# Eight neighbour-sum passes of a graph network over dense adjacency blocks

A Trainium2 kernel in raw Bass, and a series of changes to it. Each change is traced through the code, then its result is given.

pool scatters the edges into a slot table, and for each of 14 units of 448 node columns pe multiplies one-hot matrices from dve into adjacency blocks. act copies these blocks to fp16 in `A16`, sp stores them to `Ad`, and pe uses them at once for the pass 0 sums `AGG` and the counts `CNT`. Later passes load the stored blocks through ring slots and multiply them by the fp16 halves `HI` and `LO` of the node features into the seven banks of `AGB`; dve scales the sums into `AT`, and pe applies the layer weights. A flag read by the engines chooses between this path and a gather and scatter path over the edges. Every hand-over between engines is a counted semaphore.

## The inputs

The reference program's inputs, by name, type and shape:

~~~text
x: float32 [6250, 128]
src: int32 [106250]
dst: int32 [106250]
edge_attr_64: float32 [106250, 64]
L0_gnn_W1: float32 [128, 128]
L0_gnn_b1: float32 [128]
L0_gnn_W2: float32 [128, 128]
L0_gnn_b2: float32 [128]
L1_gnn_W1: float32 [128, 128]
L1_gnn_b1: float32 [128]
L1_gnn_W2: float32 [128, 128]
L1_gnn_b2: float32 [128]
L1_gnn_W3: float32 [128, 128]
L1_gnn_b3: float32 [128]
L1_gnn_W4: float32 [128, 128]
L1_gnn_b4: float32 [128]
L2_gnn_Wn: float32 [128, 128]
L2_gnn_bn: float32 [128]
L2_gnn_We: float32 [64, 128]
L2_gnn_be: float32 [128]
L2_gnn_resid: float32 [1, 128]
L3_gnn_W_l0: float32 [128, 128]
L3_gnn_b_l0: float32 [128]
L3_gnn_W_r0: float32 [128, 128]
L3_gnn_W_l1: float32 [128, 128]
L3_gnn_b_l1: float32 [128]
L3_gnn_W_r1: float32 [128, 128]
~~~

## The kernel

This version passes the check below. Parts that the changes do not touch are left out, as marked.

~~~python
import concourse.bass as bass
from concourse import mybir
from contextlib import ExitStack
P = 128
def build(nc, a, out):
    fp32 = mybir.dt.float32
    i32 = mybir.dt.int32
    f16 = mybir.dt.float16
    ALU = mybir.AluOpType
    ACT = mybir.ActivationFunctionType
    AX = mybir.AxisListType.X
    ds = bass.ds
    N, D = a["x"].shape
    E, DE = a["edge_attr_64"].shape
    NB = -(-N // P)
    NP = NB * P
    NTAIL = N - (NB - 1) * P
    J = 17
    GE = P * J
    NG = -(-E // GE)
    PTAIL = (E - (NG - 1) * GE) // J
    assert PTAIL * J == E - (NG - 1) * GE
    NT = NG * J
    PADNODE = NP - 1
    QB = 7
    NQ = NB // QB
    QN = QB * P
    UN = QN // 2
    EPS = 1e-5
    FAR = 1.0e6
    NU = NP // UN
    UH = NU // 2
    SLOTS = 3 * P
    WIN = 256
    MARGIN = 64
    LAG = 2
    G0 = [next(g for g in range(NG + 1) if g == NG or (P * g - MARGIN) // UN >= s) for s in range(NU + 1)]
    G0[0] = 0
    DLO = [UN * u // P for u in range(NU)]
    CENTRE = 14
    RING = 4
    Hd = nc.dram_tensor("h_rows", (NP, D), fp32).ap()
    Gd = nc.dram_tensor("sum_rows", (NP, D), fp32).ap()
    Ed = nc.dram_tensor("attr_rows", (NP, D), fp32).ap()
    dinv_d = nc.dram_tensor("dinv_vec", (NP,), fp32).ap()
    rc_d = nc.dram_tensor("rc_vec", (NP,), fp32).ap()
    cnt_d = nc.dram_tensor("cnt_vec", (NP,), fp32).ap()
    Td = nc.dram_tensor("edge_table", (NU * NB * SLOTS, 2), f16).ap()
    Ad = nc.dram_tensor("adjacency", (2, NB, P, UH * UN), f16).ap()
    PASSES = ["cnt", "attr"] + list(range(8))
    SELF = [0, 1, 2, 3, 4]
    with ExitStack() as ctx:
        def sb(name, shape, dt=fp32):
            return ctx.enter_context(nc.sbuf_tensor(name, shape, dt))
        def sem(name):
            return ctx.enter_context(nc.semaphore(name))
        XN = sb("XN", [P, NP])
        HN = sb("HN", [P, NP])
        HR = sb("HR", [P, NP])
        AGN = sb("AGN", [P, NP])
        AT = sb("AT", [P, NP])
        TB = sb("TB", [P, NP])
        RBW = sb("RBW", [P, NP + 2 * MARGIN])
        RB = RBW[:, MARGIN:MARGIN + NP]
        S5 = sb("S5", [P, UH * UN // 2])
        T1 = sb("T1", [P, QN])
        ST = sb("ST", [P, QB, 6])
        MV = sb("MV", [P, QB, 2])
        VE = sb("VE", [P, QB])
        SD = sb("SD", [P, QB])
        RS = sb("RS", [P, QB])
# ... lines 72 to 77 left out
        WR = AT[:, 0:6 * P].rearrange("p (k f) -> p k f", k=6)
        WT = sb("WT", [P, 6, P])
        WN = sb("WN", [P, 5, P])
        We2 = sb("We2", [P, P])
        BC = sb("BC", [P, 4])
        BR = sb("BR", [P, 7, P])
        CN = sb("CN", [P, NB])
# ... lines 85 to 89 left out
        SQ = sb("SQ", [P, NB])
# ... lines 91 to 96 left out
        HI = AGN[:, 0:NP // 2].bitcast(f16)
        LO = AGN[:, NP // 2:NP].bitcast(f16)
        MX = sb("MX", [P, NQ])
# ... lines 100 to 103 left out
        SC = sb("SC", [P, 9, 2])
# ... lines 105 to 114 left out
        MXE = T1[:, 0:NG]
        NS = dstI[:, :].bitcast(fp32)
        sni = sb("sni", [P, 2, J], i32)
        nsv = sb("nsv", [P, 2, J])
        KEY, BASE, RK, CAP, PAYW, UU, SB = (HR[:, k * NT:(k + 1) * NT] for k in range(7))
        PAY = PAYW.bitcast(f16).rearrange("p (t c) -> p t c", c=2)
        off = [0]
        def carve(cols, shape=None, dt=f16):
            w = cols // (2 if dt == f16 else 1)
            v = TB[:, off[0]:off[0] + w]
            off[0] += w
            return v.bitcast(f16) if dt == f16 else (v.bitcast(dt) if dt != fp32 else v)
        OHK = [[carve(2 * NB) for _ in range(4)] for _ in range(2)]
        OHS = [[carve(P) for _ in range(3)] for _ in range(3)]
        OHD = [[carve(UN) for _ in range(3)] for _ in range(3)]
        A16 = [[carve(UN) for _ in range(3)] for _ in range(2)]
        TAB = [carve(2 * SLOTS) for _ in range(2)]
        SLD = [carve(6 * NB, dt=fp32).rearrange("p (k n) -> p k n", n=NB) for _ in range(2)]
        JK = [carve(2 * NB) for _ in range(4)]
        POS = [carve(4, dt=i32) for _ in range(2)]
        PST = [carve(8).rearrange("p (a c) -> p a c", c=2) for _ in range(2)]
        TI = HN[:, 0:NT].bitcast(i32)
        TF = HN[:, NT:2 * NT]
        TG = HN[:, 2 * NT:3 * NT]
        FILL = HN[:, 3 * NT:3 * NT + NU * NB * SLOTS // P].bitcast(f16)
        AE = [TB[:, k * J * DE:(k + 1) * J * DE] for k in range(2)]
        AHL = [HN[:, k * J * DE:(k + 1) * J * DE].bitcast(f16).rearrange("p (j f) -> p j f", j=J) for k in range(2)]
        OHW = [HN[:, (k + 1) * J * P:(k + 2) * J * P].bitcast(f16).rearrange("p (j f) -> p j f", j=J) for k in range(1)]
        OHW.append(TB[:, J * P:2 * J * P].bitcast(f16).rearrange("p (j f) -> p j f", j=J))
        PS = ctx.enter_context(nc.psum_tensor("PS", [P, 4096], fp32))
        RP = PS[:, 0:1024]
        BP = [PS[:, 512 * (2 + k):512 * (2 + k) + UN] for k in range(3)]
        AGG, CNT = PS[:, 2560:2560 + UN], PS[:, 3072:3072 + UN]
        TP = PS[:, 3584:4096].bitcast(f16)
        CH = PS[:, 3584:4096]
        WTP = PS[:, 2560:2560 + 6 * P]
        AGB = [PS[:, 512 * k:512 * k + UN] for k in range(UH)]
        X, Y, Z = PS[:, 0:1024], PS[:, 1024:2048], PS[:, 2048:3072]
        PB, PC = PS[:, 3072:3072 + P], PS[:, 3584:3584 + P]
# ... lines 154 to 215 left out
        XU = {0: 0, 1: 7}
        YU = {0: 0, 1: 7, 2: 14, 3: 21, 4: 28, 5: 42, 6: 49, 7: 56}
        ZU = {4: 0, 5: 7, 6: 14}
        TU = {0: 0, 1: 7, 2: 14, 3: 21, 4: 28, 5: 35, 6: 42}
        LU = {0: 0, 4: 7, 5: 14, 7: 21}
        MEASURED = [0, 2, 3, 4, 5, 7]
        SMALL = [1, 6]
        EDGES = 8
        CU = {p: (k, (s_c1, s_c2, s_c3, s_c4)) for k, p in enumerate([0, 2, 3, 4, 5, 7])}
        CU[EDGES] = (0, (s_d1, s_d2, s_d3, s_d4))
        def agu(p):
            return 7 * p + (7 if p >= 4 else 0)
        def atu(p):
            return NU * p
        NGS = [G0[s + 1] - G0[s] for s in range(NU)]
        def scat_use(s, b, a_):
            return sum((9, 8)[b] for r in range(min(s, NU)) if a_ < NGS[r])
# ... lines 233 to 239 left out
        def ring(p):
            r = (TB if p == 5 else HR)[:, :].bitcast(f16)
            return [r[:, k * UH * UN:(k + 1) * UH * UN] for k in range(RING)] + [S5[:, :].bitcast(f16)]
# ... lines 243 to 249 left out
        def builds(it):
            return 1 if isinstance(it, int) and it == 16 else 3
        def slots_of(it, a_):
            return 3 if isinstance(it, int) and 3 * it + a_ < 4 else 2
        def half_of(it):
            return it // 2 if isinstance(it, int) else None
        block = ctx.enter_context(nc.Block())
        def tiles(eng, body):
            with eng.Fori(0, NG - 1) as g:
                with eng.Fori(0, J) as j:
                    body(g, j, g * J + j, P)
            with eng.Fori(0, J) as j:
                body(NG - 1, j, (NG - 1) * J + j, PTAIL)
        def rows(t):
            return t.rearrange("(b p) f -> p b f", p=P)
        def blk(t):
            return t[:, :].rearrange("p (b f) -> p b f", f=P)
        flags = {}
        def read_flag(eng, name):
            eng.wait_ge(s_flag, 1)
            flags[name] = eng.value_load(flag[0:1, 0:1], min_val=0, max_val=1)
        @block.sync
        def _(sp):
# ... lines 273 to 292 left out
            sp.dma_start(BR[:, 6, :], a["L2_gnn_resid"][0, :].partition_broadcast(P)).then_inc(s_w, 16)
            for s in range(NU + LAG):
                if 1 <= s <= NU:
                    u = s - 1
                    for b in range(2):
                        for a_ in range(4):
                            sp.wait_ge(s_sct[b][a_], 16 * scat_use(s, b, a_))
                    if u >= 2:
                        sp.wait_ge(s_tt, u - 1)
                    t = Td.rearrange("(u n r) c -> u n (r c)", u=NU, n=NB)[u]
                    for n0, sb0, n in ((0, DLO[u], NB - DLO[u]), (NB - DLO[u], 0, DLO[u])):
                        if n:
# ... lines 305 to 308 left out
                def store(it, b):
                    for a_ in range(builds(it)):
                        n = 3 * it + a_
                        sp.wait_ge(s_ev8, NB * u + n + 1)
                        k = (n + DLO[u]) % NB
                        sp.dma_start(Ad[u // UH][ds(k, 1) if not isinstance(k, int) else slice(k, k + 1), :,
                                                 (u % UH) * UN:(u % UH + 1) * UN].rearrange("o p c -> p (o c)"),
                                     A16[b][a_]).then_inc(s_aw[b][a_], 16)
                iterations(sp, store)
            for b in range(2):
                for a_ in range(3):
                    sp.wait_ge(s_aw[b][a_], 16 * NU * (9 if (b, a_) == (0, 0) else 8))
            read_flag(sp, "sp")
            def tables(p, h, g0):
                sp.dma_start(rows(Hd), h).then_inc(s_tab[p], 16)
                sp.dma_start(rows(Gd), g0).then_inc(s_tab[p], 16)
            flat = [P, NB, P]
            zero = zeros[:, :].unsqueeze(1).to_broadcast(flat)
            def attr_tile(g, j, t, n):
                sp.wait_ge(s_held, t + 1)
                size = GE if n == P else E - (NG - 1) * GE
                sp.dma_start(at[0:n, 0:DE], a["edge_attr_64"][ds(g * GE, size) if n == P else slice(g * GE, E), :]
                             .rearrange("(p j) f -> p j f", j=J)[:, ds(j, 1), :]).then_inc(s_attr, 16)
            def general(p):
                h = blk(XN if p in (0, 6) else HN)
                tables(p, h, h if p in SELF else zero)
                sp.wait_ge(s_sc[p], 16 * NT)
                sp.wait_ge(s_split, 7 * p + 7)
                if p == 4:
                    sp.dma_start(blk(AGN), rows(Ed)).then_inc(s_agn, 16)
                    sp.wait_ge(s_ax, agu(4))
                sp.dma_start(blk(AGN), rows(Gd)).then_inc(s_agn, 16)
                sp.wait_ge(s_agn, 16 * (p + 1 + (p >= 4)))
            with sp.If(flags["sp"]):
                tables("cnt", ones[:, :].unsqueeze(1).to_broadcast(flat), zero)
                sp.wait_ge(s_sc["cnt"], 16 * NT)
                with nc.allow_non_contiguous_dma(reason="one word of each row"):
                    sp.dma_start(CN[:, :], rows(Gd)[:, :, 0]).then_inc(s_cn, 16)
                    sp.wait_ge(s_cn, 16)
                    sp.dma_start(cnt_d.rearrange("(b p) -> p b", p=P), CN[:, :]).then_inc(s_cv, 16)
            with sp.Else():
                sp.wait_ge(s_at, NU)
                sp.dma_start(cnt_d.rearrange("(o n) -> o n", o=1), RB[0:1, :]).then_inc(s_cv, 16)
                sp.sem_inc(s_cn, 16)
            sp.wait_ge(s_cv, 16)
            with nc.allow_non_contiguous_dma(reason="a word of each node"):
                sp.dma_start(CN[:, :], cnt_d.rearrange("(b p) -> p b", p=P)).then_inc(s_cn, 16)
                sp.wait_ge(s_deg, 2)
                sp.dma_start(dinv_d.rearrange("(b p) -> p b", p=P), dinv[:, :]).then_inc(s_dv, 16)
                sp.dma_start(rc_d.rearrange("(b p) -> p b", p=P), rc[:, :]).then_inc(s_dv, 16)
            sp.wait_ge(s_dv, 32)
            sp.dma_start(RB, dinv_d.partition_broadcast(P)).then_inc(s_rb, 16)
            with sp.If(flags["sp"]):
                tables("attr", blk(HN), zero)
                tiles(sp, attr_tile)
                sp.wait_ge(s_sc["attr"], 16 * NT)
                sp.dma_start(Ed[:, :], Gd[:, :]).then_inc(s_dv, 16)
                sp.wait_ge(s_dv, 48)
                general(0)
            def blocks(p):
# ... lines 369 to 392 left out
        def _(pool):
# ... lines 394 to 403 left out
            for p in SMALL:
                g_.memset(SC[:, p, 0:1], 2.0 ** (CENTRE - 2))
                g_.memset(SC[:, p, 1:2], 2.0 ** (2 - CENTRE))
            for s in range(NU):
                g_.memset(TG[:, G0[s] * J:G0[s + 1] * J], float(s))
            pool.drain()
# ... lines 410 to 419 left out
            pool.wait_ge(s_init, 16)
            for s in range(NU):
                def scatter(it, b):
                    n = 17 * s + it + 1
# ... lines 424 to 427 left out
                    for a_ in range(NGS[s]):
                        g_.indirect_dma_start(out=Td[:, :], out_offset=bass.IndirectOffsetOnAxis(ap=POS[b][:, a_:a_ + 1], axis=0),
                                              in_=PST[b][:, a_, :], in_offset=None, bounds_check=NU * NB * SLOTS - 1,
                                              oob_is_err=False).then_inc(s_sct[b][a_], 16)
                iterations(pool, scatter)
            read_flag(pool, "pool")
            def general(p):
                pool.wait_ge(s_tab[p], 32)
                def tile(g, j, t, n):
                    pool.wait_ge(s_stage, NT * PASSES.index(p) + t + 1)
                    pool.sem_inc(s_scrap, 1)
                    g_.indirect_dma_start(out=msg, out_offset=None, in_=Hd[:, :],
                                          in_offset=bass.IndirectOffsetOnAxis(ap=si[:, 0:1], axis=0)).then_inc(s_g[p], 16)
                    g_.indirect_dma_start(out=old, out_offset=None, in_=Gd[:, :],
                                          in_offset=bass.IndirectOffsetOnAxis(ap=di[:, 0:1], axis=0)).then_inc(s_old[p], 16)
                    pool.wait_ge(s_new, NT * PASSES.index(p) + t + 1)
                    pool.sem_inc(s_scrap, 1)
                    g_.indirect_dma_start(out=Gd[:, :], out_offset=bass.IndirectOffsetOnAxis(ap=xi[:, 0:1], axis=0),
                                          in_=new, in_offset=None, bounds_check=NP - 1,
                                          oob_is_err=False).then_inc(s_sc[p], 16)
                tiles(pool, tile)
# ... lines 449 to 456 left out
                def keep(g, k, uses):
                    pool.wait_ge(s_nsg[k], 16 * J * uses)
                    pool.sem_inc(s_scrap, 1)
                    g_.tensor_copy(NS[:, ds(g * J, J)], nsv[:, k, :]).then_inc(s_nsc, 1)
# ... lines 461 to 474 left out
        def _(dve):
            v = nc.vector
            def three(ap):
                return ap.rearrange("p (b f) -> p b f", f=P)
# ... lines 479 to 509 left out
            def measure(p):
                n, (lane, line, one, spread) = CU[p]
                v.tensor_reduce(mx[:, :], MX[:, :], axis=AX, op=ALU.max).then_inc(lane, 1)
                dve.wait_ge(line, n + 1)
                v.tensor_reduce(m1[:, :], CH[0:1, 0:P], axis=AX, op=ALU.max).then_inc(one, 1)
                dve.wait_ge(spread, n + 1)
                v.tensor_scalar(mc[:, :], CH[:, P:P + 1], 1e-30, None, ALU.max)
# ... lines 517 to 538 left out
            for s in range(NU + LAG):
# ... lines 540 to 542 left out
                if u >= 0:
                    dve.wait_ge(s_sld, u + 1)
                def step(it, b):
                    ng = NGS[s] if s < NU else 0
                    nb = builds(it) if u >= 0 else 0
                    n0 = G0[min(s, NU)] * J + it * ng
                    def hot(a_):
                        v.tensor_scalar(OHK[b][a_], iok[:, :, :].rearrange("p a c -> p (a c)"), KEY[:, ds((G0[s] + a_) * J + it, 1)], None,
                                        ALU.is_equal).then_inc(s_oh, 1)
                    if ng:
                        hot(0)
                    for a_ in range(max(ng, nb)):
                        if a_ + 1 < ng:
                            hot(a_ + 1)
                        if a_ < nb:
                            n = NB * u + 3 * it + a_
                            if isinstance(it, int) and 3 * it + a_ == 0:
                                if n:
                                    dve.wait_ge(s_bm, n)
                            elif not (isinstance(n, int) and n <= 2):
                                dve.wait_ge(s_bm, n - 2)
                            for k in range(slots_of(it, a_)):
                                nn = ds(3 * it + a_, 1)
                                v.tensor_scalar(OHS[a_][k], iot[:, 0:P], SLD[u % 2][:, 2 * k, nn], None, ALU.is_equal)
                                last = v.tensor_scalar(OHD[a_][k], iot[:, :], SLD[u % 2][:, 2 * k + 1, nn], None, ALU.is_equal)
                            last.then_inc(s_ohb, 1)
                        if a_ < ng:
                            dve.wait_ge(s_rp, n0 + a_ + 1)
                            t = ds((G0[s] + a_) * J + it, 1)
                            v.scalar_tensor_tensor(out=JK[a_].rearrange("p (a c) -> p a c", a=2), in0=iok[:, :, :], scalar=KEY[:, t],
                                                   in1=RP[:, 64 * s:64 * s + 128].rearrange("p (a c) -> p a c", a=2)[:, :, 0:NB],
                                                   op0=ALU.is_equal, op1=ALU.mult, accum_out=RK[:, t]).then_inc(s_rk, 1)
                    if ng:
                        dve.drain()
                        for a_ in range(ng):
                            use = scat_use(s, b, a_)
                            if isinstance(it, int):
                                if use + it // 2:
                                    dve.wait_ge(s_sct[b][a_], 16 * (use + it // 2))
                            else:
                                dve.wait_ge(s_sct[b][a_], 8 * (it - b) + 16 * use)
                                dve.sem_inc(s_scrap, 1)
                        cols = slice(G0[s], G0[s] + ng)
                        v.tensor_tensor(POS[b][:, 0:ng].unsqueeze(2),
                                        RK.rearrange("p (g j) -> p g j", j=J)[:, cols, ds(it, 1)],
                                        BASE.rearrange("p (g j) -> p g j", j=J)[:, cols, ds(it, 1)], ALU.add).then_inc(s_pos, 1)
# ... lines 589 to 612 left out
            dve.wait_ge(s_f2, 1)
            v.tensor_scalar(flag[:, :], CH[:, 0:1], 0.5, None, ALU.is_gt).then_inc(s_flag, 1)
            read_flag(dve, "dve")
            def general(p):
                def tile(g, j, t, n):
                    m = NT * PASSES.index(p) + t + 1
                    v.tensor_copy(si[:, :], srcI[:, ds(t, 1)])
                    v.tensor_copy(di[:, :], dstI[:, ds(t, 1)])
                    v.tensor_scalar(Dg, ident[:, :], dstF[:, ds(t, 1)], None, ALU.mult).then_inc(s_stage, 1)
                    dve.wait_ge(s_bc, m)
                    v.tensor_scalar(M, PB, dstF[:, ds(t, 1)], None, ALU.is_equal)
                    dve.drain()
                    v.tensor_tensor_reduce(out=ML, in0=M, in1=low, scale=1.0, scalar=0.0,
                                           op0=ALU.mult, op1=ALU.add, accum_out=cl[:, :])
                    dve.drain()
                    v.tensor_scalar(far[:, :], cl[:, :], 0.5, FAR, ALU.is_gt, ALU.mult)
                    dve.drain()
                    dve.wait_ge(s_g[p], 16 * (t + 1))
                    if p == "attr":
                        v.tensor_tensor(xi[:, :], far[:, :], dstF[:, ds(t, 1)], ALU.add)
                        dve.wait_ge(s_attr, 16 * (t + 1))
                        v.tensor_tensor(msg, msg, at, ALU.mult).then_inc(s_m, 1)
                        dve.drain().then_inc(s_held, 1)
                    else:
                        v.tensor_tensor(xi[:, :], far[:, :], dstF[:, ds(t, 1)], ALU.add).then_inc(s_m, 1)
                    dve.wait_ge(s_cmb, m)
                    dve.sem_inc(s_scrap, 1)
                    dve.wait_ge(s_old[p], 16 * (t + 1))
                    v.tensor_tensor(new, PC, old, ALU.add).then_inc(s_new, 1)
                    dve.wait_ge(s_sc[p], 16 * (t + 1))
                    dve.sem_inc(s_scrap, 1)
                tiles(dve, tile)
# ... lines 645 to 672 left out
            def row(k):
                return BR[:, k, :].unsqueeze(1).to_broadcast([P, QB, P])
            def of(t, q):
                return t[:, ds(q * QB, QB)].unsqueeze(2).to_broadcast([P, QB, P])
            def norm(p, q):
# ... lines 678 to 687 left out
                for b in range(QB):
                    last = v.tensor_scalar(XN[:, ds(q * QN + b * P, P)], T1[:, b * P:(b + 1) * P], MV[:, b, 0:1], RS[:, b:b + 1],
                                           ALU.subtract, ALU.mult)
                return last
            def y_full(n):
                dve.drain()
                dve.wait_ge(s_yf, n)
            def biggest(q):
                dve.drain()
                v.tensor_reduce(MX[:, ds(q, 1)], HN[:, ds(q * QN, QN)], axis=AX, op=ALU.max, apply_absolute_value=True)
# ... lines 698 to 760 left out
            def fast_sums(p):
                for h in range(2):
                    dve.wait_ge(s_agg, 2 * (p - 1) + h + 1)
                    for k in range(UH):
                        cols = slice((UH * h + k) * UN, (UH * h + k + 1) * UN)
                        if p in (1, 2, 3, 6, 7):
                            v.scalar_tensor_tensor(out=AT[:, cols], in0=AGB[k], scalar=SC[:, p, 1:2], in1=RB[:, cols],
                                                   op0=ALU.mult, op1=ALU.mult).then_inc(s_at, 1)
                        else:
                            v.tensor_scalar(AT[:, cols], AGB[k], SC[:, p, 1:2], None, ALU.mult).then_inc(s_at, 1)
            def edge_measure():
                def group(g, k, uses):
                    dve.wait_ge(s_ael[k], 16 * uses)
                    v.tensor_reduce(MXE[:, ds(g, 1)], AE[k], axis=AX, op=ALU.max, apply_absolute_value=True).then_inc(s_aem, 1)
                group(0, 0, 1)
                with dve.Fori(0, NG // 2) as i:
                    group(2 * i + 1, 1, i + 1)
                    group(2 * i + 2, 0, i + 2)
                dve.drain()
                v.tensor_reduce(MX[:, :], MXE.rearrange("p (q g) -> p q g", q=NQ), axis=AX, op=ALU.max)
                dve.drain()
                measure(EDGES)
            def edge_sums():
                v.memset(RBW[:, :], 0.0)
                dve.wait_ge(s_nsc, NG)
                dve.drain()
                def add(g, k):
                    dve.wait_ge(s_eam, g + 2)
                    win = RBW[:, ds(P * g, WIN)]
                    v.scalar_tensor_tensor(out=win, in0=CH[:, 0:WIN], scalar=SC[:, EDGES, 1:2], in1=win,
                                           op0=ALU.mult, op1=ALU.add).then_inc(s_eae, 1)
                def group(g, k, uses):
                    e3 = AE[k].rearrange("p (j f) -> p j f", j=J)
                    dve.wait_ge(s_ael[k], uses)
                    v.tensor_tensor(e3, e3, NS[:, ds(g * J, J)].unsqueeze(2).to_broadcast([P, J, DE]), ALU.mult).then_inc(s_aes, 1)
                    if not isinstance(g, int):
                        dve.wait_ge(s_eam, g)
                    for j in range(J):
                        v.tensor_scalar(OHW[k][:, j, :], iot[:, 0:WIN], dstF[:, ds(g * J + j, 1)], None, ALU.is_equal)
                    dve.wait_ge(s_ahi, g + 1)
                    v.scalar_tensor_tensor(out=AHL[k][:, :, DE:2 * DE], in0=e3, scalar=SC[:, EDGES, 0:1], in1=AHL[k][:, :, 0:DE],
                                           op0=ALU.mult, op1=ALU.subtract).then_inc(s_ahl, 1)
                at1 = 16 * (NG // 2)
                group(0, 0, at1 + 16 + 16)
                with dve.Fori(0, (NG - 1) // 4) as i:
                    for m in range(4):
                        g = 4 * i + 1 + m
                        k = (m + 1) % 2
# ... lines 809 to 815 left out
            for p in range(1, 8):
                if p in (1, 6):
                    dve.wait_ge(s_rb, 16 if p == 1 else 32)
                with dve.If(flags["dve"]):
                    general(p)
                    general_sums(p, s_at, 2)
                with dve.Else():
                    if p == 1:
# ... lines 824 to 829 left out
        def _(act):
            c = nc.scalar
            def high(p, source):
                act.wait_ge(s_scale, p + 1)
                with act.Fori(0, NQ) as q:
                    cols = ds(q * QN, QN)
                    c.activation(HI[:, cols], source[:, cols], ACT.Copy, scale=SC[:, p, 0:1]).then_inc(s_hi, 1)
            act.wait_ge(s_key, 1)
            for s in range(NU + LAG):
                u = s - LAG
                if s == 1:
                    high(0, XN)
                def step(it, b):
                    if s < NU:
                        for a_ in range(NGS[s]):
                            use = scat_use(s, b, a_)
                            if isinstance(it, int):
                                if use + it // 2:
                                    act.wait_ge(s_sct[b][a_], 16 * (use + it // 2))
                            else:
                                act.wait_ge(s_sct[b][a_], 8 * (it - b) + 16 * use)
                                act.sem_inc(s_scrap, 1)
                        ng = NGS[s]
                        c.copy(PST[b][:, 0:ng, :],
                               PAY.rearrange("p (g j) c -> p g j c", j=J)[:, G0[s]:G0[s] + ng, ds(it, 1), :].rearrange("p g o c -> p g (o c)")
                               ).then_inc(s_pay, 1)
                    if u < 0:
                        return
                    for a_ in range(builds(it)):
                        n = NB * u + 3 * it + a_
                        if isinstance(it, int) and 3 * it + a_ == 0:
                            if n:
                                act.wait_ge(s_spm, n)
                        elif not isinstance(n, int) or n > 5:
                            act.wait_ge(s_spm, n - 5)
                            act.sem_inc(s_scrap, 1)
                        use = u * (9 if (b, a_) == (0, 0) else 8)
                        if isinstance(it, int):
                            if use + it // 2:
                                act.wait_ge(s_aw[b][a_], 16 * (use + it // 2))
                        else:
                            act.wait_ge(s_aw[b][a_], 8 * (it - b) + 16 * use)
                            act.sem_inc(s_scrap, 1)
                        act.wait_ge(s_bm, n + 1)
                        c.copy(A16[b][a_], BP[a_]).then_inc(s_ev8, 1)
                iterations(act, step)
                if 1 <= s <= NU:
                    w = s - 1
                    if w >= 2:
# ... lines 879 to 881 left out
                if u >= 0:
                    cols = slice(UN * u, UN * (u + 1))
                    act.wait_ge(s_un, u + 1)
                    c.copy(RB[:, cols], CNT)
                    c.activation(AT[:, cols], AGG, ACT.Copy, scale=SC[:, 0, 1:2]).then_inc(s_at, 1)
            read_flag(act, "act")
            act.wait_ge(s_sq, 1)
            c.activation(SQ[:, :], c1[:, :], ACT.Sqrt).then_inc(s_sr, 1)
            def root(n):
                act.wait_ge(s_var, n)
                c.activation(SD[:, :], VE[:, :], ACT.Sqrt).then_inc(s_sd, 1)
            def edge_features(wait_for):
                def load(g, k):
                    full = not isinstance(g, int) or g < NG - 1
                    n = P if full else PTAIL
                    act.dma_start(AE[k][0:n, :], a["edge_attr_64"][ds(g * GE, GE) if full else slice(g * GE, E), :]
                                  .rearrange("(p j) f -> p (j f)", j=J)).then_inc(s_ael[k], 16)
                return load
            for p in range(8):
                if p == 4:
# ... lines 902 to 906 left out
                    with act.Else():
# ... lines 908 to 911 left out
                        def highs(g, k):
                            if not (isinstance(g, int) and g == 0):
                                act.wait_ge(s_eam, g)
                                act.sem_inc(s_scrap, 1)
                            act.wait_ge(s_aes, g + 1)
                            c.activation(AHL[k][:, :, 0:DE], AE[k].rearrange("p (j f) -> p j f", j=J), ACT.Copy,
                                         scale=SC[:, EDGES, 0:1]).then_inc(s_ahi, 1)
                        def refill(g, k):
                            act.wait_ge(s_ahl, g - 1)
                            load(g, k)
# ... lines 922 to 954 left out
                elif p in (2, 3):
                    with act.Fori(0, NQ) as q:
                        act.wait_ge(s_at, atu(p) + 2 * q + 2)
                        cols = ds(q * QN, QN)
                        c.activation(TB[:, cols], AT[:, cols], ACT.Relu, bias=BC[:, p:p + 1]).then_inc(s_tb, 1)
# ... lines 960 to 973 left out
        def _(pe):
            t_ = nc.tensor
            def mm(out_, w, m, start=False):
                return t_.matmul(out_, w, m, start=start, stop=True, skip_group_check=True)
            pe.wait_ge(s_cst, 1)
            z16 = zeros[:, :].bitcast(f16)[:, 0:P]
            for k in range(2):
                mm(PS[:, 512 * k:512 * k + UN], z16, iot[:, :], start=True)
                mm(PS[:, 512 * k + UN:512 * k + 512], z16, iot[:, 0:512 - UN])
            for e in [s_xfree, s_yfree, s_zfree, s_axf, s_eam, s_eae] + s_af:
                pe.sem_inc(e, 1)
            def measured(p):
                n, (lane, line, one, spread) = CU[p]
                pe.wait_ge(lane, n + 1)
                t_.matmul(CH[0:1, 0:P], mx[:, 0:1], ident[:, :], start=True, stop=True).then_inc(line, 1)
                pe.wait_ge(one, n + 1)
                t_.matmul(CH[:, P:P + 1], ones[0:1, :], m1[0:1, 0:1], start=True, stop=True).then_inc(spread, 1)
            for s in range(NU + LAG):
                u = s - LAG
                if s == 1:
                    pe.wait_ge(s_w, 16 * 24)
                    for k in range(6):
                        last = t_.transpose(WTP[:, k * P:(k + 1) * P], WR[:, k, :], ident[:, :])
                    last.then_inc(s_wt, 1)
                    measured(0)
                if u == 0:
                    pe.wait_ge(s_split, NQ)
                def used(n, b, a_, first):
                    k = (n + DLO[u]) % NB
                    cols = ds(k * P, P) if not isinstance(k, int) else slice(k * P, k * P + P)
                    mm(AGG, HI[:, cols], A16[b][a_], start=first)
                    mm(AGG, LO[:, cols], A16[b][a_])
                    mm(CNT, O16[:, :], A16[b][a_], start=first).then_inc(s_spm, 1)
                def step(it, b):
                    ng = NGS[s] if s < NU else 0
                    nb = builds(it) if u >= 0 else 0
                    for a_ in range(max(ng, nb)):
                        t = G0[min(s, NU)] * J + it * ng + a_
                        both = range(2 if s + 1 < NU else 1)
                        if a_ < ng:
                            pe.wait_ge(s_oh, t + 1)
                            for k in both:
                                last = mm(RP[:, 64 * (s + k):64 * (s + k) + NB], Lt[:, :], OHK[b][a_][:, NB * k:NB * k + NB])
                            last.then_inc(s_rp, 1)
                        if a_ < nb:
                            n = 3 * it + a_
                            N_ = NB * u + n
                            first = isinstance(n, int) and n == 0
                            pe.wait_ge(s_ohb, N_ + 1)
                            if not (isinstance(N_, int) and N_ < 3):
                                pe.wait_ge(s_ev8, N_ if first else N_ - 2)
                            for k in range(slots_of(it, a_)):
                                last = mm(BP[a_], OHS[a_][k], OHD[a_][k], start=k == 0)
                            last.then_inc(s_bm, 1)
                            if not first:
                                if isinstance(n, int) and n == 1 and u:
                                    pe.wait_ge(s_at, u)
                                pe.wait_ge(s_ev8, N_)
                                used(n - 1, b if a_ else 1 - b, (a_ - 1) % 3, isinstance(n, int) and n == 1)
                        if a_ < ng:
                            pe.wait_ge(s_rk, t + 1)
                            for k in both:
                                mm(RP[:, 64 * (s + k):64 * (s + k) + NB], Uc[:, :], OHK[b][a_][:, NB * k:NB * k + NB])
                iterations(pe, step)
                if 1 <= s <= NU:
                    w = s - 1
                    pe.wait_ge(s_tabl[w % 2], 16 * sum(2 if DLO[x] else 1 for x in range(w % 2, w + 1, 2)))
# ... lines 1041 to 1043 left out
                    for k in range(3):
                        for c in range(2):
                            q = 64 * (2 * k + c)
                            last = t_.transpose(TP[:, q:q + NB], tab[0:NB, P * k:P * (k + 1), c], I16[0:NB, 0:NB])
                    last.then_inc(s_tt, 1)
                if u >= 0:
                    pe.wait_ge(s_ev8, NB * (u + 1))
                    used(NB - 1, 0, 0, False)
                    for blk_, c0, d0, w_ in ahead(u):
                        for part in (HI, LO):
                            mm(AGG[:, d0:d0 + w_], part[:, blk_ * P:(blk_ + 1) * P], I16[:, c0:c0 + w_])
                    pe.drain().then_inc(s_un, 1)
            pe.wait_ge(s_f1, 1)
            t_.matmul(CH[:, 0:1], ones[:, :], fl[:, 0:1], start=True, stop=True).then_inc(s_f2, 1)
            read_flag(pe, "pe")
            def general(p):
                def tile(g, j, t, n):
                    m = NT * PASSES.index(p) + t + 1
                    pe.wait_ge(s_stage, m)
                    t_.matmul(PB, ones[:, :], Dg, start=True, stop=True).then_inc(s_bc, 1)
                    pe.wait_ge(s_m, m)
                    t_.matmul(PC, M, msg, start=True, stop=True).then_inc(s_cmb, 1)
                tiles(pe, tile)
            def sums(n, loaded):
                pe.wait_ge(s_agn, 16 * loaded)
                for q in range(NQ):
                    pe.wait_ge(s_axf, n + q + 1)
                    for b in range(QB):
                        last = t_.transpose(X[:, b * P:(b + 1) * P], AGN[:, ds(q * QN + b * P, P)], ident[:, :])
                    last.then_inc(s_ax, 1)
            def node_stage(n, q, parts):
                pe.wait_ge(s_yfree, n + q + 1)
                for b in range(QB):
                    for k, (t, w) in enumerate(parts):
                        last = t_.matmul(Y[:, b * P:(b + 1) * P], t[:, ds(q * QN + b * P, P)], w,
                                         start=k == 0, stop=k == len(parts) - 1)
                last.then_inc(s_yf, 1)
            def turn(p, q, source):
                pe.wait_ge(s_zfree, ZU[p] + q + 1)
                for b in range(QB):
                    last = t_.transpose(Z[:, b * P:(b + 1) * P], source[:, ds(q * QN + b * P, P)], ident[:, :])
                last.then_inc(s_zf, 1)
            def edge_group(g, k):
                pe.wait_ge(s_ahl, g + 1)
                if not (isinstance(g, int) and g == 0):
                    pe.wait_ge(s_eae, g + 1)
                for j in range(J):
                    last = mm(CH[:, 0:WIN], AHL[k][:, j, :], OHW[k][:, j, :], start=j == 0)
                last.then_inc(s_eam, 1)
            def fast(p):
                slot = ring(p)
                pe.wait_ge(s_tb, TU[p - 1] + 7)
                pe.wait_ge(s_split, 7 * p + 7)
                for h in range(2):
                    n = 2 * (p - 1) + h
                    def block_(k, m, use, first=False):
                        pe.wait_ge(s_al[m], 16 * use)
                        cols = ds(k * P, P) if not isinstance(k, int) else slice(k * P, k * P + P)
                        for part in (HI, LO):
                            for j in range(UH):
                                if first and part is HI and h:
                                    pe.wait_ge(s_at, atu(p) + j + 1)
                                last = mm(AGB[j], part[:, cols], slot[m][:, UN * j:UN * (j + 1)], start=first and part is HI)
                        last.then_inc(s_af[m], 1)
                    block_(0, RING, n + 1, True)
                    if p == 4 and h == 0:
                        edge_group(0, 0)
                    with pe.Fori(0, (NB - 1) // RING) as i:
                        for m in range(RING):
                            block_(RING * i + 1 + m, m, 12 * n + i + 1)
                            if p == 4 and h == 0:
                                edge_group(RING * i + 1 + m, (m + 1) % 2)
                    if p in SELF:
                        for j in range(UH):
                            for blk_, c0, d0, w_ in ahead(UH * h + j):
                                for part in (HI, LO):
                                    mm(AGB[j][:, d0:d0 + w_], part[:, blk_ * P:(blk_ + 1) * P], I16[:, c0:c0 + w_])
                    pe.drain().then_inc(s_agg, 1)
                    if p == 1 and h == 0:
                        measured(EDGES)
            with pe.If(flags["pe"]):
                general("cnt")
                general("attr")
                general(0)
                sums(agu(0), 1)
                pe.wait_ge(s_at0, NQ)
            for p in range(8):
                if p:
                    with pe.If(flags["pe"]):
                        general(p)
                        if p == 4:
                            sums(agu(4) - 7, 5)
                        sums(agu(p), p + 1 + (p >= 4))
                    with pe.Else():
                        fast(p)
                pe.wait_ge(s_at, atu(p + 1))
                if p in (0, 1):
                    w = WT[:, 0, :] if p == 0 else WN[:, 0, :]
                    for q in range(NQ):
                        pe.wait_ge(s_xfree, XU[p] + q + 1)
                        for h in range(2):
                            last = t_.matmul(X[:, 512 * h:512 * h + UN], w, AT[:, ds(q * QN + h * UN, UN)], start=True, stop=True)
                        last.then_inc(s_xf, 1)
                        pe.wait_ge(s_tb, TU[p] + q + 1)
                        node_stage(YU[p], q, [(TB, WT[:, 1, :] if p == 0 else WN[:, 1, :])])
                elif p in (2, 3):
                    for q in range(NQ):
                        pe.wait_ge(s_tb, TU[p] + q + 1)
                        node_stage(YU[p], q, [(TB, WN[:, p, :])])
                elif p == 4:
                    for q in range(NQ):
                        node_stage(YU[p], q, [(AT, ident[:, :])])
                        pe.wait_ge(s_xn, q + 1)
                        turn(p, q, XN)
# ... lines 1158 to 1175 left out
                if p + 1 in MEASURED:
                    measured(p + 1)
_INS = ['x', 'src', 'dst', 'edge_attr_64', 'L0_gnn_W1', 'L0_gnn_b1', 'L0_gnn_W2', 'L0_gnn_b2', 'L1_gnn_W1', 'L1_gnn_b1',
        'L1_gnn_W2', 'L1_gnn_b2', 'L1_gnn_W3', 'L1_gnn_b3', 'L1_gnn_W4', 'L1_gnn_b4', 'L2_gnn_Wn', 'L2_gnn_bn',
        'L2_gnn_We', 'L2_gnn_be', 'L2_gnn_resid', 'L3_gnn_W_l0', 'L3_gnn_b_l0', 'L3_gnn_W_r0', 'L3_gnn_W_l1',
        'L3_gnn_b_l1', 'L3_gnn_W_r1']
def kernel(**inputs):
# ... lines 1183 to 1188 left out
    for name in _INS:
        v = _np.ascontiguousarray(inputs[name])
        arrays[f"in_{name}_dram"] = v
        aps[name] = nc.dram_tensor(f"in_{name}_dram", v.shape, _mybir.dt.from_np(v.dtype), kind="ExternalInput").ap()
    out = nc.dram_tensor("out_0_dram", inputs["x"].shape, _mybir.dt.float32, kind="ExternalOutput").ap()
# ... lines 1194 to 1197 left out
~~~

## The check

Each version is built for the chip and then run in the instruction-level simulator with its race detector on. The run must end, and the outputs must be finite and agree with the reference within bounds. A version can fail by a data race (a PSUM bank conflict among them), a semaphore race, a deadlock, NaN or inf, wrong values, a read of memory that it has not written, or a refusal by the build. The simulator fills memory that was never written with NaN and refuses most reads of bytes that still belong to an earlier tile.

## Change 1, to the kernel above

~~~diff
--- before.py
+++ after.py
@@ -1136,6 +1136,8 @@
                         sums(agu(p), p + 1 + (p >= 4))
                     with pe.Else():
                         fast(p)
+                        if p == 1:
+                            measured(EDGES)
                 pe.wait_ge(s_at, atu(p + 1))
                 if p in (0, 1):
                     w = WT[:, 0, :] if p == 0 else WN[:, 0, :]
~~~

The change adds a call of `measured(EDGES)` on pe after `fast(p)` returns for `p == 1`, beside the call already inside `fast`. Two things are to be checked: whether every matmul of this call into `CH` is ordered against dve's reads of `CH`, and whether its reads of `mx` and `m1` are ordered against dve's later writes of them in `measure`.

The first call stands after half h = 0 of `fast(1)`. The first `block_` of half h = 1 waits with `pe.wait_ge(s_at, atu(p) + j + 1)`, counts 15 to 21: 14 come from act in pass 0, the next seven from dve's `fast_sums(1)`. That function also waits for `s_agg` at 2, which pe gives after h = 1, and pe reaches h = 1 only past `pe.wait_ge(lane, n + 1)`. dve therefore runs `edge_measure` before `fast_sums(1)`, and at 21 its reads of `CH` are over. Its next ones, in `measure(2)`, wait for `line` and `spread` at 2, which pe gives in `measured(2)`, after the new matmuls. `fast_sums` reads banks 0 to 6; `CH` is bank 7.

`m1` is next written behind that `line` count. `mx` is next reduced from `MX`, which `biggest(q)` takes from `HN`, the features of pass 2. Those come from pass 1's `node_stage`, issued after the new call. The Trainium skill (TensorE: Matmul & The Clock Gate) states that matmuls complete in program order, so the new read of `mx` precedes that maximum.

Verdict: it passes the check.

Result: the version passed the check.

## Change 2, to the kernel above

~~~diff
--- before.py
+++ after.py
@@ -787,7 +787,7 @@
                 def add(g, k):
                     dve.wait_ge(s_eam, g + 2)
                     win = RBW[:, ds(P * g, WIN)]
-                    v.scalar_tensor_tensor(out=win, in0=CH[:, 0:WIN], scalar=SC[:, EDGES, 1:2], in1=win,
+                    v.scalar_tensor_tensor(out=win, in0=CH[:, WIN * k:WIN * (k + 1)], scalar=SC[:, EDGES, 1:2], in1=win,
                                            op0=ALU.mult, op1=ALU.add).then_inc(s_eae, 1)
                 def group(g, k, uses):
                     e3 = AE[k].rearrange("p (j f) -> p j f", j=J)
@@ -1085,10 +1085,10 @@
                 last.then_inc(s_zf, 1)
             def edge_group(g, k):
                 pe.wait_ge(s_ahl, g + 1)
-                if not (isinstance(g, int) and g == 0):
-                    pe.wait_ge(s_eae, g + 1)
+                if not isinstance(g, int):
+                    pe.wait_ge(s_eae, g)
                 for j in range(J):
-                    last = mm(CH[:, 0:WIN], AHL[k][:, j, :], OHW[k][:, j, :], start=j == 0)
+                    last = mm(CH[:, WIN * k:WIN * (k + 1)], AHL[k][:, j, :], OHW[k][:, j, :], start=j == 0)
                 last.then_inc(s_eam, 1)
             def fast(p):
                 slot = ring(p)
~~~

The change gives `edge_group` and `add` a half of `CH` chosen by `k`, and lowers pe's wait on `s_eae` from `g + 1` to `g`. Two things are to be checked: whether pe's matmuls into one half are kept apart from dve's read of the other half in that PSUM bank, and whether `s_eae` at `g` shows that the half being rewritten has been read.

`CH` is `PS[:, 3584:4096]`, 512 fp32 or 2048 bytes: exactly bank 7, on all 128 partitions. The halves 0:256 and 256:512 differ in bytes but not in bank. `add(0, 0)` waits for `s_eam` at 2, one from pe's start and one from the last matmul of `edge_group(0, 0)`, and then reads 0:256. pe meanwhile goes through the matmuls of the next `block_` and reaches `edge_group(1, 1)`, whose 17 matmuls write 256:512. Its wait on `s_ahl` at 2 is met by dve's `group(1, 1)`, which builds operands without touching `CH` and asks `s_eam` only for 1, the count from pe's start. That wait would be needless after `add(0, 0)`, which itself waits for 2, so `group(1, 1)` stands before `add(0, 0)` on dve. Its wait on `s_eae` at 1 is met by pe's own initial increment. Nothing holds these matmuls until `add(0, 0)` has read.

`s_eae` at `g` means g - 1 finished adds, so `add(g - 2)` is done and the rewritten half itself is free. The bytes are safe; the bank is not. The Trainium skill (PSUM — Partial Sum Buffer) states that two engines may not access one bank in the same quadrant together, even at disjoint columns. pe's write and dve's read collide.

Verdict: it fails with a data race.

Result: the version failed with a data race.

~~~text
PsumBankConflict: PSUM bank conflict (core 0): DVE READ(PS) and the earlier PE WRITE(PS) both use PSUM bank 7, partitions 0-31, and nothing orders them: the earlier instruction is PE instruction #11664 and engine DVE is only synchronized with PE instructions through #11640. Two engines may not access one 2048-byte PSUM bank within the same 32-partition quadrant at the same time, reads included and whether or not their bytes overlap (here partitions 0-127 on PE and 0-127 on DVE): the bank is one single-ported RAM per partition and the hardware does not arbitrate. On trn2 the NEFF runs to completion and NRT reports TRAINIUM_NC_ERROR_TYPE_PSUM_COLLISION (NRT_EXEC_COMPLETED_WITH_ERR, code 1004), a colliding read can return corrupted data and a colliding Activation or DVE write is mostly dropped; measured for every pairing of a PE write, an Activation read or write and a DVE read or write in one block, clean across quadrants and across banks. Order the two with a semaphore wait, or put them on different banks. (neuron-cc's scheduler fences such pairs, in a pass concourse does not run; Tile serializes the accesses to each PSUM bank.)
[cut]
~~~

## Change 3, to the kernel above

~~~diff
--- before.py
+++ after.py
@@ -347,7 +347,6 @@
                     sp.wait_ge(s_cn, 16)
                     sp.dma_start(cnt_d.rearrange("(b p) -> p b", p=P), CN[:, :]).then_inc(s_cv, 16)
             with sp.Else():
-                sp.wait_ge(s_at, NU)
                 sp.dma_start(cnt_d.rearrange("(o n) -> o n", o=1), RB[0:1, :]).then_inc(s_cv, 16)
                 sp.sem_inc(s_cn, 16)
             sp.wait_ge(s_cv, 16)
~~~

The change removes sp's wait for `s_at` to reach `NU` before the DMA that stores `RB[0:1, :]` to `cnt_d`. Two things are to be checked: whether `s_flag`, read in `read_flag`, is ordered after all of act's copies of `CNT` into `RB`, and whether the later DMA from `dinv_d` into `RB` is ordered after those same copies.

act fills `RB` one unit at a time with `c.copy(RB[:, cols], CNT)`, 448 columns after `act.wait_ge(s_un, u + 1)`. The last copy, u = 13, waits for `s_un` at 14, from pe's `pe.drain().then_inc(s_un, 1)`. From that drain pe goes on to `s_f1`, the matmul that gives `s_f2`, dve's `flag` and `s_flag`. pe's last meetings with act before the drain are `s_ev8` at 686, act's final `A16` copy, and `s_at` at 13, the end of unit 12. Both precede the copy of unit 13 on act. The flag and that copy thus run side by side behind the same drain. sp, holding the flag, stores all 6272 words of `RB[0:1, :]`, whose last 448 act may still be writing.

The load of `dinv_d` into `RB` stands behind `s_deg` at 2 and `s_dv` at 32. `dinv` needs the root that act computes with `ACT.Sqrt` into `SQ`, issued after all 14 copies on a queue that is strict FIFO. That write is ordered; the earlier store to `cnt_d` is the race.

Verdict: it fails with a data race.

Result: the version failed with a data race.

~~~text
RaceCondition: Single-core race (core 0)
READ(RBW) without proper synchronization with prior op WRITE(RBW) which is Activation instruction #972, but this READ is only synchronized with Activation instructions through #971. The current op is SDMA packets on HWDGE queue of SP (qSPDynamicHW) engines 0 (#744 on engine 0).
Prior Instruction I-16193 : ACT TensorCopy wait:S[unit_summed]>=14 out=[dt.float32@RBW_set+5888:[[6400, 128], [1, 448]]] in=[dt.float32@PS_set+3072:[[4096, 128], [1, 448]]] 
Current Instruction I-1799 :  SP DMACopy out=[dt.float32@cnt_vec_set:[[6272, 1], [1, 6272]]] in=[dt.float32@RBW_set+64:[[6400, 1], [1, 6272]]] queue=qSPDynamicHW mode=Copy oob_is_err=True cce_op=AluOpType.bypass single_packet=False ant_dge_precooked=True  update:S[cnt_stored]+=16
~~~
